# A change to a kernel

A Trainium2 kernel in raw Bass. Each change is traced through the code before it is run; then its result is given, and at the end why.

## The inputs

From the reference program:

~~~python
kernel_name = 'mk_adaln_d2_jaxref_r8_ff32f7'
~~~

The reference program's inputs, by name, type and shape:

~~~text
L0_attn_x: float32 [1, 1024, 512]
L0_attn_Wq: float32 [512, 512]
L0_attn_Wk: float32 [128, 512]
L0_attn_Wv: float32 [128, 512]
L0_attn_Wo: float32 [512, 512]
L0_ffn_gate_w: float32 [512, 8]
L0_ffn_up_w: float32 [512, 1024]
L0_ffn_down_w: float32 [1024, 512]
L0_ffn_fc1_w: float32 [512, 256]
L0_ffn_fc2_w: float32 [256, 512]
L0_ffn_expert_w: float32 [256, 256]
L0_ffn_ln_gamma: float32 [512]
L0_ffn_ln_beta: float32 [512]
L0_c: float32 [1, 512]
L0_wmod: float32 [512, 3072]
L1_attn_w_down: float32 [128, 512]
L1_attn_b_down: float32 [128]
L1_attn_w_up: float32 [512, 128]
L1_attn_b_up: float32 [512]
L1_attn_gate1: float32 []
L1_attn_hy_in_w: float32 [552, 128]
L1_attn_hy_conv_w: float32 [288, 1, 7]
L1_attn_hy_conv_b: float32 [288]
L1_attn_hy_dt_bias: float32 [4]
L1_attn_hy_A_log: float32 [4]
L1_attn_hy_D: float32 [4]
L1_attn_hy_fcD_w: float32 [4, 256]
L1_attn_hy_norm_w: float32 [256]
L1_attn_hy_out_w: float32 [128, 256]
L1_ffn_w1: float32 [1376, 512]
L1_ffn_w3: float32 [1376, 512]
L1_ffn_w2: float32 [512, 1376]
L1_ffn_lora_A1: float32 [16, 512]
L1_ffn_lora_B1: float32 [1376, 16]
L1_ffn_lora_A3: float32 [16, 512]
L1_ffn_lora_B3: float32 [1376, 16]
L1_ffn_lora_A2: float32 [16, 1376]
L1_ffn_lora_B2: float32 [512, 16]
L1_c: float32 [1, 512]
L1_wmod: float32 [512, 3072]
~~~

## The kernel

This version passes the check below. Parts that the changes do not touch are left out, as marked.

~~~python
from contextlib import ExitStack
import concourse.bass as bass
from concourse import mybir
F32 = mybir.dt.float32
F32R = mybir.dt.float32r
I32 = mybir.dt.int32
BF16 = mybir.dt.bfloat16
ALU = mybir.AluOpType
ACT = mybir.ActivationFunctionType
AXX = mybir.AxisListType.X
P = 128
T = 1024
D = 512
NT = T // P
KC = D // P
# ... lines 16 to 20 left out
HID0, LAT, NE = 1024, 256, 8
HC0 = HID0 // P
# ... lines 23 to 30 left out
HT_W, ACT_W, WR_W = 0, 8192, 8192 + 22528
X_B = SB0 + 4 * AR_WORDS
XN_B = X_B + 16384
RAW_B = XN_B + 8192
# ... lines 35 to 39 left out
class Order:
# ... lines 41 to 43 left out
    def add(self, name):
        assert name not in self.at, name
        self.at[name] = (self.n, 0)
        self.n += 1
# ... lines 48 to 51 left out
    def before(self, name, turn=0):
        base, per = self.at[name]
        return base + turn * per if per else base
# ... lines 55 to 59 left out
    def add(self, name, bank=None):
        assert name not in self.at, name
        if bank is None:
            bank = self.next
            self.next = (self.next + 1) % 8
        self.at[name] = (bank, self.count[bank], 0)
        self.count[bank] += 1
# ... lines 67 to 77 left out
    def get(self, name, turn=0):
        b, c, per = self.at[name]
        return b, (c + turn * per if per else c)
MIXER = [("mid", 0, 0), ("in", 0, 0), ("fd", 0, 0), ("ln", 0, 1), ("mid", 0, 1), ("out", 0, 0), ("in", 0, 1),
         ("scale", 0, 0), ("fd", 0, 1), ("in", 1, 0), ("out", 0, 1), ("fd", 1, 0), ("scale", 0, 1), ("in", 1, 1),
         ("lora", 0, 0), ("out", 1, 0), ("fd", 1, 1), ("scale", 1, 0), ("out", 1, 1), ("up", 0, 0), ("scale", 1, 1),
         ("up", 0, 1), ("up", 1, 0), ("up", 1, 1)]
# ... lines 85 to 87 left out
MIXER_DVE = [("fd", 0, 0), ("rows", 0, 0), ("dg", 0, 0), ("scale", 0, 0), ("fd", 0, 1), ("centred", 0, 0),
             ("centred", 0, 1), ("dg", 0, 1), ("fd", 1, 0), ("scale", 0, 1), ("rest", 0, 0), ("merge", 0, 0),
             ("rest", 0, 1), ("dg", 1, 0), ("fd", 1, 1), ("scale", 1, 0), ("dg", 1, 1), ("up", 0, 0), ("scale", 1, 1),
             ("up", 0, 1), ("up", 1, 0), ("up", 1, 1)]
# ... lines 92 to 98 left out
def plan():
    banks, pieces, prods = Banks(), Order(), Order()
    banks.add("mod0", bank=0)
    banks.add("mod0T", bank=1)
    for c in range(KC):
        banks.add(("ln", 0, 0, c), bank=2 + c)
    banks.add(("k", 0), bank=6)
    for c in range(KC):
        banks.add(("ln", 0, 1, c), bank=c)
    for name, b in ((("q", 0, 0), 7), (("k", 1), 4), (("q", 0, 1), 5), (("v", 0), 6), (("v", 1), 7), (("q", 1, 0), 4),
                    (("q", 1, 1), 5), (("q", 2, 0), 6), (("q", 2, 1), 7), (("vT", 0), 4), (("vT", 1), 5),
                    (("q", 3, 0), 6), (("q", 3, 1), 7)):
        banks.add(name, bank=b)
    banks.attn = list(banks.count)
    banks.add("modT")
    for hf in range(2):
        for c in range(KC):
            banks.add(("aT", hf, c))
    def turned(L, hf):
        for c in range(KC):
# ... lines 119 to 124 stand in the diff
        banks.add(("gate", hf))
        for m in range(2):
# ... lines 127 to 137 stand in the diff
        if t == 6:
            turned(2, 0)
    for kind, y, hf in MIXER:
        if kind == "ln":
            turned(2, 1)
        elif kind == "mid":
            banks.add(("mid", hf))
        elif kind == "in":
            for m in range(2):
                banks.add(("xs", y, hf, m))
            for m in range(2):
                banks.add(("z", y, hf, m))
        elif kind == "fd":
            for m in range(2):
                banks.add(("fd", y, hf, m))
        elif kind == "out":
            banks.add(("hout", y, hf))
            banks.add(("ssq", y, hf))
# ... lines 156 to 161 left out
        elif kind == "up":
# ... lines 163 to 165 left out
    for hf in range(2):
# ... lines 167 to 174 left out
    banks.loop([x for j in range(2) for x in
                [("lora", "L", j), ("lora3", "L", j), ("h1", "L", j, 0), ("h3", "L", j, 0),
                 ("h1", "L", j, 1), ("h3", "L", j, 1)]], HC1 // 2 - 1)
    for k in range(W2_AHEAD):
        banks.add(("lora2", k))
    for hf in range(2):
        banks.add(("h1", "E", 0, hf))
        banks.add(("h3", "E", 0, hf))
    for q in range(2):
        for t in range(4):
            banks.add(("down", q, t), bank=4 * q + t)
# ... lines 186 to 188 left out
    for k in range(2):
        pieces.add(("wqkv", k))
    for k in range(2):
        pieces.add(("wo", k))
    pieces.add("fc1")
    pieces.add("gate")
    pieces.add("expert")
    pieces.add("fc2")
    pieces.loop([("up", 0), ("down", 0), ("up", 1), ("down", 1)], HC0 // 2)
    pieces.add("hout")
    pieces.add("wup")
    for c in range(3):
        pieces.add(("w13", c))
    pieces.loop([("w13", "L", 0), ("w13", "L", 1)], HC1 // 2 - 1)
    base = pieces.at[("w13", 0)][0]
    pieces.at[("w13", "even")] = (base + 2, 2)
    pieces.at[("w13", "last")] = (base + HC1 - 1, 0)
    for k in range(W2_PIECES):
        pieces.add(("w2", k))
    prods.loop([("up", j, hf) for j in range(2) for hf in range(2)], HC0 // 2)
    for hf in range(2):
# ... lines 210 to 212 left out
    for hf in range(2):
        prods.add(("g", "E", 0, hf))
    return banks, pieces, prods
def width(i, kh):
    return min(P * (i + 1), 512) if kh == 0 else P * (i - 3)
def score_units():
    units = []
    for i in range(NT):
# ... lines 221 to 226 left out
LATER = next(s for s, (i, _, _, _) in enumerate(SUNITS) if i >= NT // 2)
# ... lines 228 to 265 left out
ROUNDS = NT + 1
def transposed_units():
    units = []
    for r in range(ROUNDS):
        for p in range(4):
            if r <= p:
                units.append((r, p))
            else:
                i = NT - 1 - p
                units.append((i, i) if r == p + 1 else (r - p - 2, i))
    return units
def strip(i):
    return min(i, NT - 1 - i)
def att_slot(i):
    return i if i < 4 else NT + 3 - i
# ... lines 281 to 286 left out
for i in range(NT):
    assert sorted(j for j, k in TUNITS if k == i) == list(range(i + 1))
FIRST_J = [next(j for j, k in TUNITS if k == i) for i in range(NT)]
LAST_J = [[j for j, k in TUNITS if k == i][-1] for i in range(NT)]
DIAG = [[k for k in range(4 * r, 4 * r + 4) if TUNITS[k][0] == TUNITS[k][1]] for r in range(ROUNDS)]
DIAGS_TO = [sum(len(DIAG[q]) for q in range(r + 1)) for r in range(ROUNDS)]
assert DIAGS_TO[-1] == NT
POOL_MASKED = 1
def masks_by_gpsimd(n, r):
    return NT * (n - POOL_MASKED) + DIAGS_TO[r]
def adaln_two_blocks(nc, a, out):
    banks, pieces, prods = plan()
    with ExitStack() as ctx:
# ... lines 300 to 321 left out
        K = 256
        hT = [ar(HT_W, KC, T), ar(HT_W + KC * T, KC, T)]
        x = at("x", [P, NT, D], F32, X_B)
        xnb = at("xnb", [P, 4, D], F32, XN_B)
        raw = at("raw", [P, 2, 1024], F32, RAW_B)
# ... lines 327 to 329 left out
        vtok = at("vtok", [P, NT, P], F32, ACT_B + 81920)
        wkv = at("wkv", [P, KC, 2 * P], F32, ACT_B + 64 * 1024)
        vr = at("vr", [P, NT, 32], F32, ACT_B + 81920 + 4096)
# ... lines 333 to 349 left out
        att = at("att", [P, NT, D], F32, WR_B + 16 * 1024)
# ... lines 351 to 357 left out
        aTr = [ar(ACT_W, KC, T), ar(ACT_W + 16 * K, KC, T)]
        u = [ar(ACT_W, HC0, T), ar(ACT_W + 32 * K, HC0, T)]
# ... lines 360 to 362 left out
        WexT = [ar(ACT_W + 84 * K, 2, LAT), ar(ACT_W + 86 * K, 2, LAT)]
# ... lines 364 to 368 left out
        Wd0 = [ar(WR_W, HC0, D), ar(WR_W + 16 * K, HC0, D)]
        Wf2 = [ar(WR_W + 32 * K, 2, D), ar(WR_W + 36 * K, 2, D)]
# ... lines 371 to 387 left out
        rt = at("rt", [P, NT, D], F32, WR_B + 16 * 1024)
# ... lines 389 to 401 left out
        ident = at("ident", [P, P], F32)
# ... lines 403 to 423 left out
        mxp = at("mxp", [P, 2, G, NT], F32)
        nm = at("nm", [P, G * NT], F32)
        rec = at("rec", [P, 2, G, 4], F32)
        top = at("top", [P, NT, 8], F32)
        s2 = at("s2", [P, NT], F32)
# ... lines 429 to 433 left out
        ps = ctx.enter_context(nc.psum_tensor("ps", [P, 8, 512], F32))
# ... lines 435 to 438 left out
        full_b = [sem(f"bank{b}_full") for b in range(8)]
        read_b = [sem(f"bank{b}_read") for b in range(8)]
        raw_in = [sem(f"raw{s}_loaded") for s in range(2)]
        piece_done, piece_scaled = sem("piece_split"), sem("piece_scaled")
# ... lines 443 to 478 left out
        pr_first, pr_hi, pr_lo = sem("factor_ready"), sem("product_hi_ready"), sem("product_lo_ready")
# ... lines 480 to 492 left out
        def filled(eng, job, turn=0):
            b, n = banks.get(job, turn)
            eng.wait_ge(full_b[b], n + 1)
            return b
        def evacuated(eng, job, turn=0):
            b, n = banks.get(job, turn)
            eng.wait_ge(read_b[b], n + 1)
        def bank_of(eng, job, turn=0):
            b, n = banks.get(job, turn)
            if not (isinstance(n, int) and n == 0):
                eng.wait_ge(read_b[b], n)
            return b
        def piece_slot(name):
            return pieces.at[name][0] % 2
        def raw_loaded(eng, name, turn=0):
            base, per = pieces.at[name]
            eng.wait_ge(raw_in[base % 2], 16 * (base // 2 + 1) + (8 * per * turn if per else 0))
            return base % 2
        def weights(eng, name, turn=0):
            eng.wait_ge(piece_done, pieces.before(name, turn) + 1)
# ... lines 513 to 546 left out
        def _(sp):
            def load_piece(name, src, cols_, turn=0):
                n = pieces.before(name, turn)
                s = piece_slot(name)
                if not (isinstance(n, int) and n < 2):
                    sp.wait_ge(piece_done, n - 1)
                sp.dma_start(raw[:, s, 0:cols_], src).then_inc(raw_in[s], 16)
# ... lines 554 to 558 left out
            sp.dma_start(ident[:, :], a["ident"]).then_inc(ident_in, 16)
# ... lines 560 to 629 left out
            for k in range(2):
                load_piece(("wo", k), a["wo"][:, 1024 * k:1024 * (k + 1)], 1024)
            load_piece("fc1", a["fc1"], 1024)
            load_piece("gate", a["gate"], KC * NE)
            load_piece("expert", a["expert"], 2 * LAT)
            load_piece("fc2", a["fc2"], 1024)
# ... lines 636 to 639 left out
            with sp.Fori(0, HC0 // 2) as i:
                for j in range(2):
                    for kind in ("up", "down"):
                        load_piece((kind, j), a[kind][bass.ds(2 * i + j, 1)].rearrange("o p n -> (o p) n"), D, i)
            filled(sp, ("up", 1, 1), HC0 // 2 - 1)
# ... lines 645 to 647 left out
            filled(sp, ("routed", NT - 1))
# ... lines 649 to 656 left out
            weights(sp, "wup")
# ... lines 658 to 670 left out
            sp.wait_ge(r_ready, NT)
# ... lines 672 to 678 left out
            for t in range(NT):
                evacuated(sp, ("down", t // 4, t % 4))
                sp.dma_start(out[t * P:(t + 1) * P, :], x[:, t, :]).then_inc(out_done, 16)
            sp.wait_ge(out_done, 16 * NT)
        @block.tensor
        def _(pe):
            def mm(outp, lhs, rhs, start, stop):
                return nc.tensor.matmul(outp, lhs, rhs, start=start, stop=stop, skip_group_check=True)
            def mm3(outp, lhs, rhs, start, stop):
                mm(outp, lhs[0], rhs[0], start, False)
                mm(outp, lhs[0], rhs[1], False, False)
                return mm(outp, lhs[1], rhs[0], False, stop)
            def hilo(pair, f):
                return f(pair[0]), f(pair[1])
            def ln_turn(L, hf):
                pe.wait_ge(ln_xn, 8 * L + 4 * hf + 4)
                for c in range(KC):
                    b = bank_of(pe, ("ln", L, hf, c))
                    for t in range(4):
                        last = nc.tensor.transpose(ps[:, b, t * P:(t + 1) * P], xnb[:, t, c * P:(c + 1) * P],
                                                   ident[:, :])
                    last.then_inc(full_b[b], 1)
# ... lines 701 to 714 left out
            b = bank_of(pe, "mod0")
# ... lines 716 to 720 left out
            last.then_inc(full_b[b], 1)
            evacuated(pe, "mod0")
            pe.wait_ge(ident_in, 16)
            b = bank_of(pe, "mod0T")
            for k in range(2):
                last = nc.tensor.transpose(ps[:, b, k * P:(k + 1) * P], full[:, 0, k * P:(k + 1) * P], ident[:, :])
            last.then_inc(full_b[b], 1)
            ln_turn(0, 0)
            def project(name, hf, w, fresh=False, chunks=range(KC)):
                b = bank_of(pe, name) if chunks[0] == 0 else banks.get(name)[0]
                for kc in chunks:
                    if fresh:
                        evacuated(pe, ("ln", 0, hf, kc))
                    last = mm(ps[:, b, :], w[:, kc, :], h0T[:, kc, tok[hf]], kc == 0, kc == KC - 1)
                if chunks[-1] == KC - 1:
                    last.then_inc(full_b[b], 1)
# ... lines 737 to 742 left out
            def values_turn(hf):
                evacuated(pe, ("v", hf))
                b = bank_of(pe, ("vT", hf))
                for t in range(4):
                    last = nc.tensor.transpose(ps[:, b, tl(t)], full[:, hf, tl(t)], ident[:, :])
                last.then_inc(full_b[b], 1)
# ... lines 749 to 756 left out
            def s_unit(h, s):
# ... lines 758 to 760 left out
                before = slots_before(h, s)
                if before >= 2:
                    pe.wait_ge(s_read, before - 1)
# ... lines 764 to 773 left out
            def max_turn(h):
                pe.wait_ge(s_read, slots_before(h, NS) - 1)
                pe.wait_ge(nm_ready, h + 1)
                nc.tensor.transpose(ps[0:32, 0, 0:P], nm[:, :], ident[:, :]).then_inc(s_full, 1)
# ... lines 778 to 810 left out
            def ctx_turn(n, at):
                for b in range(2):
                    pe.wait_ge(s_read, at + b - 1)
                    pe.wait_ge(o_copied, 2 * n + b + 1)
                    for g in range(G):
                        last = nc.tensor.transpose(ps[:, 2 * b, tl(g)], ot[:, b, tl(g)], ident[:, :])
# ... lines 817 to 871 left out
            b = bank_of(pe, "modT")
            nc.tensor.transpose(ps[:, b, 0:40], full[0:40, 1, 0:P], ident[0:40, 0:40]).then_inc(full_b[b], 1)
            pe.wait_ge(s_read, ctx_at(NKV - 1) + 2)
            for hf in range(2):
                for c in range(KC):
                    b = bank_of(pe, ("aT", hf, c))
                    for t in range(4):
                        last = nc.tensor.transpose(ps[:, b, tl(t)], att[:, att_slot(4 * hf + t), c * P:(c + 1) * P], ident[:, :])
                    last.then_inc(full_b[b], 1)
            weights(pe, ("wo", 1))
            for t in range(NT):
                b = bank_of(pe, ("wo", t))
                if t == 0:
                    for kc in range(KC):
                        pe.wait_ge(sp_hi, kc + 1)
                        mm(ps[:, b, :], aTr[0][:, kc, tl(t)], Wo[0][:, kc, :], kc == 0, False)
                        mm(ps[:, b, :], aTr[0][:, kc, tl(t)], Wo[1][:, kc, :], False, False)
                    for kc in range(KC):
                        evacuated(pe, ("aT", 0, kc))
                        last = mm(ps[:, b, :], aTr[1][:, kc, tl(t)], Wo[0][:, kc, :], False, kc == KC - 1)
                    last.then_inc(full_b[b], 1)
                    continue
                if t == 4:
                    for c in range(KC):
                        evacuated(pe, ("aT", 1, c))
                for kc in range(KC):
# ... lines 898 to 903 stand in the diff
                weights(pe, "gate")
                b = bank_of(pe, ("gate", hf))
                first_after_ln(1, hf, ps[0:NE, b, :], Wg).then_inc(full_b[b], 1)
                for m in range(2):
                    b = bank_of(pe, ("fc1", hf, m))
                    for kc in range(KC):
                        last = mm3(ps[:, b, :], hilo(Wf1, lambda w: w[:, m, kc, :]),
                                   hilo(hT, lambda h: h[:, kc, tok[hf]]), kc == 0, kc == KC - 1)
# ... lines 912 to 924 stand in the diff
            for t in range(NT):
                last = nc.tensor.transpose(ps[:, b, NE * t:NE * t + NE], lg[:, tl(t)], ident[0:NE, 0:NE])
            last.then_inc(full_b[b], 1)
            with pe.Fori(0, HC0 // 2) as i:
                for j in range(2):
                    weights(pe, ("up", j), i)
                    for hf in range(2):
                        b = bank_of(pe, ("up", j, hf), i)
                        for kc in range(KC):
# ... lines 934 to 962 stand in the diff
                               kc == 0, kc == 1)
                last.then_inc(full_b[b], 1)
                if t == 6:
                    ln_turn(2, 0)
            def lora(name, c, turn=0):
                for which, (kind, o) in enumerate((("lora", 0), ("lora3", HC1 * P))):
                    b = bank_of(pe, (kind, *name), turn)
                    for kc in range(KC):
                        last = mm(ps[:, b, kc * P:(kc + 1) * P],
                                  Ast[:, 512 * which + kc * P:512 * which + (kc + 1) * P],
                                  Bst[:, bass.ds(o + c * P, P)], True, True)
                    last.then_inc(full_b[b], 1)
            for kind, y, hf in MIXER:
                src = midf if y == 0 else hof
                if kind == "ln":
                    ln_turn(2, 1)
                elif kind == "mid":
                    pe.wait_ge(mixw_in, 48)
                    b = bank_of(pe, ("mid", hf))
                    for kc in range(KC):
                        evacuated(pe, ("ln", 2, hf, kc))
                        last = mm(ps[:, b, :], Wdn[:, kc, :], h2T[:, kc, tok[hf]], kc == 0, kc == KC - 1)
                    last.then_inc(full_b[b], 1)
                elif kind == "in":
                    if y == 0:
                        evacuated(pe, ("mid", hf))
                    else:
                        pe.wait_ge(ho_ready, hf + 1)
                    for job, m0 in (("xs", 2), ("z", 0)):
                        for m in range(2):
                            b = bank_of(pe, (job, y, hf, m))
                            mm(ps[:, b, :], Whi[:, m0 + m, :], src[:, tok[hf]], True, True).then_inc(full_b[b], 1)
                elif kind == "fd":
                    for m in range(2):
                        evacuated(pe, ("xs", y, hf, m))
                    for m in range(2):
                        b = bank_of(pe, ("fd", y, hf, m))
                        for kc in range(2):
                            last = mm(ps[:, b, :], Wfd[:, kc, m, :], xs[:, kc, tok[hf]], kc == 0, kc == 1)
                        last.then_inc(full_b[b], 1)
                elif kind == "out":
                    weights(pe, "hout")
                    b = bank_of(pe, ("hout", y, hf))
# ... lines 1006 to 1008 left out
                    last.then_inc(full_b[b], 1)
                    pe.wait_ge(sq_ready, 4 * y + 2 * hf + 2)
                    b = bank_of(pe, ("ssq", y, hf))
# ... lines 1012 to 1014 left out
                    last.then_inc(full_b[b], 1)
                elif kind == "scale":
                    pe.wait_ge(dg_ready, 2 * y + hf + 1)
                    b = bank_of(pe, ("rbc", y, hf))
                    mm(ps[:, b, :], ones[:, :], dg[:, :, :].rearrange("p t n -> p (t n)"), True, True)\
                        .then_inc(full_b[b], 1)
# ... lines 1021 to 1024 left out
                elif kind == "up":
                    weights(pe, "wup")
                    pe.wait_ge(ho_ready, 2 + y + 1)
                    for t in (4 * y + 2 * hf, 4 * y + 2 * hf + 1):
                        b = bank_of(pe, ("wup", t))
                        mm(ps[:, b, :], hof[:, tl(t)], Wuo[:, :], True, True).then_inc(full_b[b], 1)
            def gated(name, piece, slot, halves=(0, 1), turn=0, fresh=False, whiches=(0, 1)):
                weights(pe, piece, turn)
                for hf in halves:
                    for which in whiches:
                        kind = ("h1", "h3")[which]
                        b = bank_of(pe, (kind, *name, hf), turn)
                        if fresh and which == 0:
                            first_after_ln(3, hf, ps[:, b, :], [w[:, 0, :, :] for w in W13[slot]]).then_inc(full_b[b], 1)
                            continue
                        for kc in range(KC):
                            last = mm3(ps[:, b, :], hilo(W13[slot], lambda w: w[:, which, kc, :]),
                                       hilo(hT, lambda h: h[:, kc, tok[hf]]), kc == 0, kc == KC - 1)
                        last.then_inc(full_b[b], 1)
            def lora2(c):
                b = bank_of(pe, ("lora2", c))
                mm(ps[:, b, :], Ast[:, 1024 + c * P:1024 + (c + 1) * P], Bst[:, 2 * HC1 * P:2 * HC1 * P + D], True, True)\
                    .then_inc(full_b[b], 1)
# ... lines 1048 to 1063 left out
            def down(q, c, t):
                b = bank_of(pe, ("down", q, t)) if c == 0 else banks.get(("down", q, t))[0]
                last = mm3(ps[:, b, :], hilo(gT, lambda h: h[:, c, tl(4 * q + t)]), W2[c], c == 0, c == HC1 - 1)
                if c == HC1 - 1:
                    last.then_inc(full_b[b], 1)
            for k in range(W2_AHEAD, W2_AHEAD + 4):
                lora2(k)
            for q in range(1):
                for c in range(HC1):
                    if W2_AHEAD + 4 + c < HC1:
                        lora2(W2_AHEAD + 4 + c)
                    if c in (0, HC1 - 1):
                        pe.wait_ge(pr_lo, 2 * HC0 + 2 * (HC1 - 1 if c == 0 else HC1))
                    weights(pe, ("w2", c // 2))
                    for t in range(4):
                        down(0, c, t)
            for t in range(4):
                for c in range(HC1):
                    down(1, c, t)
        @block.scalar
        def _(act):
# ... lines 1085 to 1097 left out
            def split_hi(job, dst):
                b = filled(act, job)
                A(dst, ps[:, b, :], ACT.Copy).then_inc(sp_hi, 1)
# ... lines 1101 to 1108 left out
            def sort_queries(k):
                s = raw_loaded(act, ("wqkv", k))
                for c in range(2):
                    ins = A(wq[:, 2 * k + c, :].rearrange("p (n g d) -> p g n d", n=NKV, g=G),
                            raw[:, s, c * D:(c + 1) * D].rearrange("p (g n d) -> p g n d", g=G, n=NKV),
                            ACT.Copy).then_inc(wq_sorted, 1)
                act.wait_ge(wq_sorted, 2 * k + 2)
                nc.scalar.sem_inc(piece_done, 1)
# ... lines 1117 to 1119 left out
            def queries_out(c, hf):
                b = filled(act, ("q", c, hf))
                A(qraw[c - 1][:, tok[hf]], ps[:, b, :], ACT.Copy).then_inc(read_b[b], 1)
                evacuated(act, ("q", c, hf))
                nc.scalar.sem_inc(q_raw, 1)
# ... lines 1125 to 1130 left out
            evacuated(act, "mod0T")
# ... lines 1132 to 1151 left out
                queries_out(3, hf)
            def copy_ctx(n):
                act.wait_ge(pv_done, n * ROUNDS + ROUNDS)
                if n:
                    act.wait_ge(s_full, ctx_at(n - 1) + 2)
                for b in range(2):
                    A(ot[:, b, :], ps[:, 6 + b, :], ACT.Copy).then_inc(o_copied, 1)
            def head_body(n):
                for k in range(NTU):
                    if k == 2 and n:
                        copy_ctx(n - 1)
                    act.wait_ge(t_full, n * NTU + k + 1)
                    if k >= PRING or n:
                        act.wait_ge(pv_done, n * ROUNDS + (k - PRING) // 4 + 1)
                    A(pr[:, k % PRING, :], ps[:, 4 + k % 2, :], ACT.Exp, scale=float(DH) ** -0.5).then_inc(exp_done, 1)
            for n in range(NKV):
                head_body(n)
            copy_ctx(NKV - 1)
# ... lines 1170 to 1184 stand in the diff
                b = filled(act, name, i)
                A(full[:, s, :], ps[:, b, :], ACT.Relu).then_inc(pr_first, 1)
                evacuated(act, name, i)
                A(u[0][:, bass.ds(2 * i + j, 1), tok[hf]].rearrange("p o n -> p (o n)"), xnb[:, s, :], ACT.Copy)\
                    .then_inc(pr_hi, 1)
            def down_hi(i, j):
                s = raw_loaded(act, ("down", j), i)
                A(Wd0[0][:, bass.ds(2 * i + j, 1), :].rearrange("p o n -> p (o n)"), raw[:, s, 0:D], ACT.Copy)\
                    .then_inc(dn_hi, 1)
            def up_turn(i, more):
                for j in range(2):
                    if j == 0:
                        down_hi(i, 1)
                    elif more:
                        down_hi(i + 1, 0)
                    for hf in range(2):
                        relu_unit(i, j, hf)
            ln_split(act, 1, 1)
            down_hi(0, 0)
# ... lines 1204 to 1212 stand in the diff
                    for c in range(KC):
                        ln_second(0, c)
                if t >= 2:
                    act.wait_ge(y_var, t - 1)
                b = filled(act, ("routed", t))
                A(full[:, t % 2, :], ps[:, b, :], ACT.Copy, scale=s2[:, t:t + 1]).then_inc(read_b[b], 1)
            def load_table(kind, k):
                A(unused[:, k:k + 1], eps[:, :], kind)
            def w13_hi(piece, slot, job, turn=0):
                evacuated(act, job, turn)
                A(W13[slot][0][:, :, :, :].rearrange("p a c n -> p (a c n)"), raw[:, piece_slot(piece), :], ACT.Copy)\
                    .then_inc(w_hi, 1)
            def squares(y, hf):
                for m in range(2):
                    act.wait_ge(yz_ready, 4 * y + 2 * hf + m + 1)
                    if y == 1:
                        filled(act, ("ssq", 0, hf))
# ... lines 1230 to 1232 left out
            for kind, y, hf in MIXER_ACT:
# ... lines 1234 to 1255 left out
                elif kind == "out":
# ... lines 1257 to 1262 left out
                    evacuated(act, ("hout", y, hf))
                    nc.scalar.sem_inc(hor_ready, 1)
# ... lines 1265 to 1269 left out
                    nc.scalar.sem_inc(read_b[b], 1)
# ... lines 1271 to 1283 left out
            def gate_hi(i, name, c, hf):
                s = prods.at[("g", *name, hf)][0] % 2
                evacuated(act, ("h3", *name, hf), i)
# ... lines 1287 to 1309 left out
            def w2_hi(c):
                act.wait_ge(w2_scaled, c + 1)
                A(W2[c][0], raw[:, piece_slot(("w2", c // 2)), D * (c % 2):D * (c % 2) + D], ACT.Copy).then_inc(w_hi, 1)
# ... lines 1313 to 1321 left out
        def _(dve):
# ... lines 1323 to 1338 left out
            def ln_norm(L, hf, tiles=range(4)):
                dve.wait_ge(ln_rstd, 2 * L + hf + 1)
                if 2 * L + hf:
                    before = divmod(2 * L + hf - 1, 2)
                    if before[0] in SPLIT_LNS:
                        ln_split(dve, *before)
                    else:
                        filled(dve, ("ln", *before, KC - 1))
# ... lines 1347 to 1349 left out
            def ln_full(L, hf):
# ... lines 1351 to 1361 left out
                for c in range(1, KC, 2):
                    evacuated(dve, ("ln", L, hf, c))
                    V.tensor_tensor(hT[1][:, c, tok[hf]], turned_chunk(L, hf, c), hT[0][:, c, tok[hf]].bitcast(F32),
                                    ALU.subtract).then_inc(ln_lo_v, 1)
            def split_lo(order_n, job, hi, dst):
                dve.wait_ge(sp_hi, order_n + 1)
                b = banks.get(job)[0]
                V.tensor_tensor(dst, ps[:, b, :], hi.bitcast(F32), ALU.subtract).then_inc(read_b[b], 1)
# ... lines 1370 to 1388 left out
            def first_modulation():
                dve.wait_ge(ident_in, 16)
                V.tensor_copy(identb[:, :], ident[:, :]).then_inc(k_ones, 1)
# ... lines 1392 to 1402 left out
            def rope_end(n):
                evacuated(dve, ("q", 0, n // 2) if n % 2 else ("k", n // 2))
# ... lines 1405 to 1496 left out
            dve.wait_ge(maxp_init, 1)
            def swap_queries(c):
                dve.wait_ge(q_raw, 2 * c)
                for half in range(2):
                    V.stream_shuffle(qsw[c - 1][:, tok[half]], qraw[c - 1][:, tok[half]], swap).then_inc(sw_done, 1)
            for s in range(NS):
                s_unit(0, s)
                if s in (8, 14):
                    swap_queries(1 + (8, 14).index(s))
            evacuated(dve, ("vT", 1))
            maxima(0)
            for s in range(AHEAD):
                s_unit(1, s)
            swap_queries(3)
            for n in range(NKV - 1):
                head_body(n, True, n < NKV - 2, n > 0)
            dve.wait_ge(ga_in, 16)
# ... lines 1514 to 1535 stand in the diff
                if t % 4 == 3:
                    evacuated(dve, ("wo", t))
                    ln_stat(t // 4, 3)
                    ln_finish(1, t // 4)
                if t == 3:
                    dve.wait_ge(lpart_out, 48)
                    ln_norm(1, 0)
                if t == 5:
                    ln_full(1, 0)
            ln_norm(1, 1)
# ... lines 1546 to 1556 stand in the diff
            ins.then_inc(read_b[b], 1)
            evacuated(dve, "gateT")
            V.tensor_tensor(s2[:, :], top[:, :, 0], top[:, :, 1], ALU.add).then_inc(s_top, 1)
            dve.wait_ge(ffbc_in, 48)
            link(floor_gate(gb0[:, :], gb0t[:, :]))
            link(V.tensor_tensor(bb[:, :], bb[:, :], gb0[:, :], ALU.mult))
            V.tensor_tensor(gg[:, :], gg[:, :], gb0[:, :], ALU.mult).then_inc(gg_ready, 1)
            with dve.Fori(0, HC0 // 2) as i:
                for j in range(2):
                    for hf in range(2):
                        name = ("up", j, hf)
                        k = prods.before(name, i)
                        s = prods.at[name][0] % 2
                        dve.wait_ge(pr_first, k + 1)
                        b = banks.at[name][0]
                        V.tensor_tensor(xnb[:, s, :], ps[:, b, :], full[:, s, :], ALU.mult).then_inc(read_b[b], 1)
                        dve.wait_ge(pr_hi, k + 1)
                        c = bass.ds(2 * i + j, 1)
# ... lines 1575 to 1583 stand in the diff
                link(V.tensor_scalar(yb[:, s, :], yb[:, s, :], ymv[:, s, 0:1], yrs[:, s, :], ALU.subtract, ALU.mult))
                link(V.tensor_tensor(yb[:, s, :], yb[:, s, :], gg[:, :], ALU.mult))
                dve.wait_ge(bb_added, t + 1)
                V.tensor_tensor(x[:, t, :], x[:, t, :], yb[:, s, :], ALU.add).then_inc(x_mlp, 1)
            dve.wait_ge(gg_ready, 1)
            for t in range(NT + 1):
                if t < NT:
                    s = t % 2
                    evacuated(dve, ("routed", t))
                    b = filled(dve, ("shared", t))
                    if t >= 2:
                        dve.wait_ge(x_mlp, t - 1)
                    V.tensor_tensor(yb[:, s, :], ps[:, b, :], full[:, s, :], ALU.add).then_inc(read_b[b], 1)
                    evacuated(dve, ("shared", t))
                    link(V.bn_stats(yst[:, s, :], yb[:, s, :]))
                    link(V.bn_aggr(ymv[:, s, :], yst[:, s, :]))
                    V.tensor_scalar(yve[:, s, :], ymv[:, s, 1:2], EPS, None, ALU.add).then_inc(y_var, 1)
                if t:
# ... lines 1602 to 1611 left out
            dve.wait_ge(x_mlp, NT)
# ... lines 1613 to 1615 left out
            def merge(piece, jobs, turn=0):
                s = raw_loaded(dve, piece, turn)
                for which, job in enumerate(jobs):
                    b = filled(dve, job, turn)
                    r = raw[:, s, 512 * which:512 * which + 512]
# ... lines 1621 to 1629 left out
            for kind, y, hf in MIXER_DVE:
# ... lines 1631 to 1641 left out
                elif kind == "fd":
                    for m in range(2):
# ... lines 1644 to 1649 left out
                        evacuated(dve, ("z", y, hf, m))
                        evacuated(dve, ("fd", y, hf, m))
# ... lines 1652 to 1656 left out
                elif kind == "dg":
# ... lines 1658 to 1660 left out
                    V.tensor_tensor(dg[:, :, :], ident[:, :].unsqueeze(1).to_broadcast([P, 4, P]),
                                    hrs[:, :].unsqueeze(2).to_broadcast([P, 4, P]), ALU.mult).then_inc(dg_ready, 1)
                elif kind == "scale":
# ... lines 1664 to 1666 left out
                    if y == 0:
                        V.tensor_tensor(o, ps[:, b, :], hor[:, tok[hf]], ALU.mult).then_inc(ho_ready, 1)
                        dve.wait_ge(ho_ready, hf + 1)
                        nc.vector.sem_inc(read_b[b], 1)
                    else:
                        filled(dve, ("z", 1, hf, 1))
                        V.tensor_tensor(o, ps[:, b, :], hor[:, tok[hf]], ALU.mult).then_inc(read_b[b], 1)
                        evacuated(dve, ("rbc", y, hf))
# ... lines 1675 to 1679 left out
                elif kind == "up":
                    for t in (4 * y + 2 * hf, 4 * y + 2 * hf + 1):
                        add_x(("wup", t), t, x[:, t, :])
                        if t % 4:
                            evacuated(dve, ("wup", t - 1))
                            ln_stat(y, t % 4 - 1)
                    if hf:
                        evacuated(dve, ("wup", t))
# ... lines 1688 to 1697 left out
            def gate_unit(i, name, c, halves=(0, 1)):
                for hf in halves:
                    pn = ("g", *name, hf)
                    k = prods.before(pn, i)
                    s = prods.at[pn][0] % 2
                    evacuated(dve, ("h1", *name, hf), i)
# ... lines 1704 to 1706 left out
                    V.tensor_tensor(gT[1][:, bass.ds(c, 1), tok[hf]].rearrange("p o n -> p (o n)"), xnb[:, s, :],
                                    gT[0][:, bass.ds(c, 1), tok[hf]].rearrange("p o n -> p (o n)").bitcast(F32),
                                    ALU.subtract).then_inc(pr_lo, 1)
# ... lines 1710 to 1721 left out
            def merge2(c):
                s = raw_loaded(dve, ("w2", c // 2))
                b = filled(dve, ("lora2", c))
                r = raw[:, s, D * (c % 2):D * (c % 2) + D]
                V.scalar_tensor_tensor(out=r, in0=ps[:, b, :], scalar=2.0, in1=r, op0=ALU.mult, op1=ALU.add)\
                    .then_inc(read_b[b], 1)
                evacuated(dve, ("lora2", c))
# ... lines 1729 to 1734 left out
            for q in range(2):
                for t in range(4):
                    add_x(("down", q, t), 4 * q + t, x[:, 4 * q + t, :])
        @block.gpsimd
        def _(pool):
# ... lines 1740 to 1744 left out
            def split(name, n, hi, lo, turn=0, loaded=False, last=True, at=0):
                s = piece_slot(name)
                if not loaded:
                    base, per = pieces.at[name]
                    wait_before(raw_in[s], 16 * (base // 2 + 1) + (8 * per * turn if per else 0))
                r = raw[:, s, at:at + n]
                link(tscopy(hi, r))
                ins = nc.gpsimd.tensor_tensor(lo, r, hi.bitcast(F32), ALU.subtract)
                if last:
                    ins.then_inc(piece_done, 1)
            count = nc.gpsimd.alloc_register("count_waited_for")
            def wait_before(sem_, value):
                if isinstance(value, int):
# ... lines 1758 to 1770 left out
            def ln_lo_(L, hf):
                for c in range(0, KC, 2):
                    evacuated(pool, ("ln", L, hf, c))
                    nc.gpsimd.tensor_tensor(hT[1][:, c, tok[hf]], turned_chunk(L, hf, c), hT[0][:, c, tok[hf]].bitcast(F32),
                                            ALU.subtract).then_inc(ln_lo_g, 1)
# ... lines 1776 to 1849 left out
            evacuated(pool, ("vT", 0))
            evacuated(pool, ("vT", 1))
# ... lines 1852 to 1859 left out
            pool.wait_ge(lraw_in, 16)
            link(tscopy(lpart[:, 0, :], lraw[:, :]))
            link(nc.gpsimd.tensor_tensor(lraw[:, :], lraw[:, :], lpart[:, 0, :], ALU.subtract))
            link(tscopy(lpart[:, 1, :], lraw[:, :]))
            nc.gpsimd.tensor_tensor(lpart[:, 2, :], lraw[:, :], lpart[:, 1, :], ALU.subtract).then_inc(lpart_ready, 1)
            for n in range(2, NKV):
                head_pool(n)
            for j in range(KC):
                k, half = divmod(j, 2)
                if j == 0:
                    pool.wait_ge(ga_ready, 1)
                    pool.wait_ge(q_out, 48)
                if half == 0:
                    raw_loaded(pool, ("wo", k))
                r = raw[:, piece_slot(("wo", k)), D * half:D * half + D]
                link(nc.gpsimd.tensor_tensor(r, r, gabc[:, :], ALU.mult))
                split(("wo", k), D, Wo[0][:, j, :], Wo[1][:, j, :], loaded=True, last=half == 1, at=D * half)
# ... lines 1877 to 1908 stand in the diff
            for t in range(NT):
                nc.gpsimd.tensor_tensor(x[:, t, :], x[:, t, :], bb[:, :], ALU.add).then_inc(bb_added, 1)
                pool.wait_ge(y_var, t + 1)
                nc.gpsimd.tensor_tensor(yrs[:, t % 2, :], yve[:, t % 2, :], mh[:, 0:1], ALU.pow).then_inc(y_rstd, 1)
                if t == 4:
                    rstd(2, 0)
            rstd(2, 1)
            def rest(t):
                pool.wait_ge(rn_ready, t + 1)
                nc.gpsimd.tensor_tensor(x[:, t, :], x[:, t, :], Bbc[:, :], ALU.add).then_inc(xb_ready, 1)
            def w13_lo(slot, name, k):
                pool.wait_ge(w_hi, k + 1)
                nc.gpsimd.tensor_tensor(W13[slot][1].rearrange("p a b c -> p (a b c)"), raw[:, piece_slot(name), :],
                                        W13[slot][0].rearrange("p a b c -> p (a b c)").bitcast(F32),
                                        ALU.subtract).then_inc(piece_done, 1)
            raw_loaded(pool, "hout")
            s = piece_slot("hout")
            for k in range(2):
                ins = nc.gpsimd.tensor_scalar(Who[:, k, :], raw[:, s, P * k:P * k + P], cols[:, C_NW + k:C_NW + k + 1], 0.0,
# ... lines 1928 to 1930 left out
            ins.then_inc(piece_done, 1)
            for kind, y, hf in MIXER_POOL:
# ... lines 1933 to 1941 left out
                elif kind == "wup":
                    raw_loaded(pool, "wup")
                    pool.wait_ge(rows_ready, 1)
                    nc.gpsimd.tensor_tensor(Wuo[:, :], raw[:, piece_slot("wup"), 0:D], t36[:, :], ALU.mult)\
                        .then_inc(piece_done, 1)
# ... lines 1947 to 1952 left out
            ln_lo_(3, 0)
            ln_lo_(3, 1)
# ... lines 1955 to 1958 left out
            for c in range(HC1):
                pool.wait_ge(w_hi, HC1 + c + 1)
                ins = nc.gpsimd.tensor_tensor(W2[c][1], raw[:, piece_slot(("w2", c // 2)), D * (c % 2):D * (c % 2) + D],
                                              W2[c][0].bitcast(F32), ALU.subtract)
                if c % 2 or c == HC1 - 1:
                    ins.then_inc(piece_done, 1)
# ... lines 1965 to 1977 left out
def _layout(np, i):
# ... lines 1979 to 1986 left out
    d["wo"] = chunks(g("L0_attn_Wo").T)
    d["cos"], d["sin"] = _rope(np)
    d["ident"] = np.eye(P, dtype=np.float32)
# ... lines 1990 to 2005 left out
    d["fc1"] = c(outchunks(g("L0_ffn_fc1_w")).transpose(1, 0, 2)).reshape(P, -1)
    d["gate"] = chunks(g("L0_ffn_gate_w"))
    d["expert"] = chunks(g("L0_ffn_expert_w"))
    d["fc2"] = chunks(g("L0_ffn_fc2_w"))
    d["up"] = outchunks(g("L0_ffn_up_w"))
    d["down"] = g("L0_ffn_down_w").reshape(HC0, P, D)
# ... lines 2012 to 2044 left out
~~~

## The check

Each version is built for the chip and then run in the instruction-level simulator with its race detector on. The run must end, and the outputs must be finite and agree with the reference within bounds. A version can fail by a data race, a semaphore race, a deadlock, NaN or inf, wrong values, a read of memory that it has not written, or a refusal by the build. The simulator fills memory that was never written with NaN and refuses most reads of bytes that still belong to an earlier tile.

## Change 1, to the kernel above

~~~diff
--- before.py
+++ after.py
@@ -119,6 +119,8 @@
             banks.add(("ln", L, hf, c))
     for t in range(NT):
         banks.add(("wo", t))
+        if t == 1:
+            banks.add("expertT")
         if t == 5:
             turned(1, 0)
     for hf in range(2):
@@ -127,11 +129,10 @@
             banks.add(("fc1", hf, m))
         if hf == 0:
             turned(1, 1)
-            banks.add("expertT")
+            for kc in range(2):
+                banks.add(("routed_w", kc))
     banks.add("gateT")
     banks.loop([("up", j, hf) for j in range(2) for hf in range(2)], HC0 // 2)
-    for kc in range(2):
-        banks.add(("routed_w", kc))
     for t in range(NT):
         banks.add(("shared", t))
         banks.add(("routed", t))
@@ -898,6 +899,14 @@
                     last = mm3(ps[:, b, :], hilo(aTr, lambda h: h[:, kc, tl(t)]), hilo(Wo, lambda w: w[:, kc, :]),
                                kc == 0, kc == KC - 1)
                 last.then_inc(full_b[b], 1)
+                if t == 1:
+                    s = raw_loaded(pe, "expert")
+                    b = bank_of(pe, "expertT")
+                    for m in range(2):
+                        for kc in range(2):
+                            last = nc.tensor.transpose(ps[:, b, LAT * m + P * kc:LAT * m + P * kc + P],
+                                                       raw[:, s, LAT * kc + P * m:LAT * kc + P * m + P], ident[:, :])
+                    last.then_inc(full_b[b], 1)
                 if t == 5:
                     ln_turn(1, 0)
             for hf in range(2):
@@ -912,13 +921,14 @@
                     last.then_inc(full_b[b], 1)
                 if hf == 0:
                     ln_turn(1, 1)
-                    s = raw_loaded(pe, "expert")
-                    b = bank_of(pe, "expertT")
-                    for m in range(2):
-                        for kc in range(2):
-                            last = nc.tensor.transpose(ps[:, b, LAT * m + P * kc:LAT * m + P * kc + P],
-                                                       raw[:, s, LAT * kc + P * m:LAT * kc + P * m + P], ident[:, :])
-                    last.then_inc(full_b[b], 1)
+                    evacuated(pe, "expertT")
+                    weights(pe, "fc2")
+                    for kc in range(2):
+                        b = bank_of(pe, ("routed_w", kc))
+                        for m in range(2):
+                            last = mm3(ps[:, b, :], hilo(WexT, lambda w: w[:, m, kc * P:(kc + 1) * P]),
+                                       hilo(Wf2, lambda w: w[:, m, :]), m == 0, m == 1)
+                        last.then_inc(full_b[b], 1)
             evacuated(pe, ("gate", 0))
             evacuated(pe, ("gate", 1))
             b = bank_of(pe, "gateT")
@@ -934,29 +944,24 @@
                             last = mm3(ps[:, b, :], hilo(Wup[j], lambda w: w[:, kc, :]),
                                        hilo(hT, lambda h: h[:, kc, tok[hf]]), kc == 0, kc == KC - 1)
                         last.then_inc(full_b[b], 1)
-            evacuated(pe, "expertT")
-            weights(pe, "fc2")
-            for kc in range(2):
-                b = bank_of(pe, ("routed_w", kc))
-                for m in range(2):
-                    last = mm3(ps[:, b, :], hilo(WexT, lambda w: w[:, m, kc * P:(kc + 1) * P]), hilo(Wf2, lambda w: w[:, m, :]),
-                               m == 0, m == 1)
-                last.then_inc(full_b[b], 1)
-            for hf in range(2):
-                for m in range(2):
-                    evacuated(pe, ("fc1", hf, m))
-            pe.wait_ge(pr_lo, 2 * HC0)
+            pe.wait_ge(pr_lo, 2 * HC0 - 2)
             for t in range(NT):
                 if t == 0:
-                    weights(pe, ("down", 1), HC0 // 2 - 1)
+                    weights(pe, ("down", 0), HC0 // 2 - 1)
                 b = bank_of(pe, ("shared", t))
                 for kc in range(HC0):
+                    if t == 0 and kc == HC0 - 1:
+                        weights(pe, ("down", 1), HC0 // 2 - 1)
+                        pe.wait_ge(pr_lo, 2 * HC0)
                     last = mm3(ps[:, b, :], hilo(u, lambda h: h[:, kc, tl(t)]), hilo(Wd0, lambda w: w[:, kc, :]),
                                kc == 0, kc == HC0 - 1)
                 last.then_inc(full_b[b], 1)
                 if t == 0:
                     for kc in range(2):
                         evacuated(pe, ("routed_w", kc))
+                if t % 4 == 0:
+                    for m in range(2):
+                        evacuated(pe, ("fc1", t // 4, m))
                 b = bank_of(pe, ("routed", t))
                 for kc in range(2):
                     last = mm3(ps[:, b, :], hilo(lat, lambda h: h[:, kc, tl(t)]), hilo(Wf2, lambda w: w[:, kc, :]),
@@ -1170,15 +1175,19 @@
             for hf in range(2):
                 for c in range(KC):
                     split_hi(("aT", hf, c), aTr[0][:, c, tok[hf]])
+            split_hi("expertT", WexT[0].rearrange("p a b -> p (a b)"))
             evacuated(act, "modT")
             for hf in range(2):
                 for c in range(KC):
                     ln_full_hi(1, hf, c, modc[:, 8 + c:9 + c], modc[:, 4 + c:5 + c])
+                if hf:
+                    filled(act, ("routed_w", 1))
+                    for kc in range(2):
+                        split_hi(("routed_w", kc), Wf2[0][:, kc, :])
                 b = filled(act, ("gate", hf))
                 A(lg[:, tok[hf]], ps[0:NE, b, :], ACT.Copy).then_inc(read_b[b], 1)
                 for m in range(2):
                     split_hi(("fc1", hf, m), lat[0][:, m, tok[hf]])
-            split_hi("expertT", WexT[0].rearrange("p a b -> p (a b)"))
             def relu_unit(i, j, hf):
                 name = ("up", j, hf)
                 s = prods.at[name][0] % 2
@@ -1204,9 +1213,6 @@
             with act.Fori(0, HC0 // 2 - 1) as i:
                 up_turn(i, True)
             up_turn(HC0 // 2 - 1, False)
-            filled(act, ("routed_w", 1))
-            for kc in range(2):
-                split_hi(("routed_w", kc), Wf2[0][:, kc, :])
             act.wait_ge(s_top, 1)
             for t in range(NT):
                 if t == NT - 1:
@@ -1514,22 +1520,25 @@
             floor_gate(gabc[:, :], gtmp[:, :]).then_inc(ga_ready, 1)
             head_body(NKV - 1, False, False, True)
             ctx_norm(NKV - 1)
+            for c in range(KC):
+                split_lo(c, ("aT", 0, c), aTr[0][:, c, tok[0]], aTr[1][:, c, tok[0]])
             b = filled(dve, "modT")
             link(V.tensor_copy(modc[:, :], ps[:, b, 0:40]))
             for c0 in (8, 20):
                 link(V.tensor_scalar(modc[:, c0:c0 + 4], modc[:, c0:c0 + 4], 1.0, None, ALU.add))
             V.tensor_scalar(modc[:, 32:36], modc[:, 32:36], 1.0, None, ALU.add).then_inc(read_b[b], 1)
-            n = 0
-            for hf in range(2):
-                for c in range(KC):
-                    split_lo(n, ("aT", hf, c), aTr[0][:, c, tok[hf]], aTr[1][:, c, tok[hf]])
-                    n += 1
+            for c in range(KC):
+                split_lo(KC + c, ("aT", 1, c), aTr[0][:, c, tok[1]], aTr[1][:, c, tok[1]])
+            n = 2 * KC
             def add_x(job, t, other):
                 b = filled(dve, job)
                 V.tensor_tensor(x[:, t, :], ps[:, b, :], other, ALU.add).then_inc(read_b[b], 1)
                 return job
             for t in range(NT):
                 add_x(("wo", t), t, x[:, t, :])
+                if t == 1:
+                    split_lo(n, "expertT", *(w.rearrange("p a b -> p (a b)") for w in WexT))
+                    n += 1
                 if t % 4:
                     evacuated(dve, ("wo", t - 1))
                     ln_stat(t // 4, t % 4 - 1)
@@ -1546,11 +1555,12 @@
             for hf in range(2):
                 if hf:
                     ln_full(1, 1)
+                    for kc in range(2):
+                        split_lo(n, ("routed_w", kc), Wf2[0][:, kc, :], Wf2[1][:, kc, :])
+                        n += 1
                 for m in range(2):
                     split_lo(n, ("fc1", hf, m), lat[0][:, m, tok[hf]], lat[1][:, m, tok[hf]])
                     n += 1
-            split_lo(n, "expertT", *(w.rearrange("p a b -> p (a b)") for w in WexT))
-            n += 1
             b = filled(dve, "gateT")
             for t in range(NT):
                 ins = V.max(top[:, t, :], ps[:, b, NE * t:NE * t + NE])
@@ -1575,9 +1585,6 @@
                         V.tensor_tensor(u[1][:, c, tok[hf]].rearrange("p o n -> p (o n)"), xnb[:, s, :],
                                         u[0][:, c, tok[hf]].rearrange("p o n -> p (o n)").bitcast(F32),
                                         ALU.subtract).then_inc(pr_lo, 1)
-            for kc in range(2):
-                split_lo(n, ("routed_w", kc), Wf2[0][:, kc, :], Wf2[1][:, kc, :])
-                n += 1
             def mlp_norm(t):
                 s = t % 2
                 dve.wait_ge(y_rstd, t + 1)
@@ -1877,32 +1884,35 @@
             split("fc1", 1024, Wf1[0].rearrange("p a b c -> p (a b c)"), Wf1[1].rearrange("p a b c -> p (a b c)"))
             pool.wait_ge(s_read, ctx_at(NKV - 1) + 2)
             split("gate", KC * NE, Wg[0].rearrange("p a b -> p (a b)"), Wg[1].rearrange("p a b -> p (a b)"))
+            filled(pool, "expertT")
+            nc.gpsimd.sem_inc(piece_done, 1)
             rstd(1, 0)
             ln_lo_(1, 0)
+            filled(pool, ("wo", NT - 1))
+            split("fc2", 1024, Wf2[0].rearrange("p a b -> p (a b)"), Wf2[1].rearrange("p a b -> p (a b)"))
             rstd(1, 1)
-            ln_lo_(1, 1)
-            filled(pool, "expertT")
-            nc.gpsimd.sem_inc(piece_done, 1)
-            def up_pieces(turn, j):
-                c = 2 * turn + j
-                if not (isinstance(turn, int) and turn == 0):
-                    filled(pool, ("up", j, 1), turn - 1)
+            def up_split(turn, j):
                 split(("up", j), D, Wup[j][0].rearrange("p a b -> p (a b)"), Wup[j][1].rearrange("p a b -> p (a b)"),
                       turn)
-                if isinstance(turn, int) and turn == 0:
-                    filled(pool, ("fc1", 1, 1))
+            def down_lo(turn, j):
+                c = 2 * turn + j
                 pool.wait_ge(dn_hi, c + 1)
                 nc.gpsimd.tensor_tensor(Wd0[1][:, bass.ds(c, 1), :].rearrange("p o n -> p (o n)"),
                                         raw[:, piece_slot(("down", j)), 0:D],
                                         Wd0[0][:, bass.ds(c, 1), :].rearrange("p o n -> p (o n)").bitcast(F32),
                                         ALU.subtract).then_inc(piece_done, 1)
-            split("fc2", 1024, Wf2[0].rearrange("p a b -> p (a b)"), Wf2[1].rearrange("p a b -> p (a b)"))
-            for j in range(2):
-                up_pieces(0, j)
+            up_split(0, 0)
+            ln_lo_(1, 1)
+            filled(pool, ("fc1", 1, 1))
+            down_lo(0, 0)
+            up_split(0, 1)
+            down_lo(0, 1)
             with pool.Fori(0, HC0 // 2 - 1) as i:
                 chain.enter(i, 2)
                 for j in range(2):
-                    up_pieces(i + 1, j)
+                    filled(pool, ("up", j, 1), i)
+                    up_split(i + 1, j)
+                    down_lo(i + 1, j)
             chain.leave(HC0 // 2 - 1)
             pool.wait_ge(gg_ready, 1)
             pool.wait_ge(ln_xn, 16)
~~~

### Trace

1. Hunks in order.
- plan: `expertT` follows `("wo",1)`; `routed_w` 0,1 follow `turned(1,1)`.
- PE: the expert transposes move into the wo loop at t=1. The `routed_w` matmuls follow `ln_turn(1,1)`. The waits before `shared` are split and the `fc1` waits go to t=0,4.
- ACT: `split_hi("expertT")` follows the aT splits; `split_hi(routed_w)` sits at hf=1; both touch `sp_hi`, `WexT[0]`, `Wf2[0]`.
- DVE: aT hf 0 `split_lo` precedes modT; `expertT` at t=1; `routed_w` after `ln_full(1,1)`.
- Pool: the expert `piece_done` increment comes earlier, then `filled(pool,("wo",7))` and the fc2 split; up/down are reordered.

2. Banks. All earlier jobs name their bank, so `next`=0 at modT. modT 0; aT(0,c) 1-4; aT(1,c) 5,6,7,0; wo0 1; wo1 2; expertT 3; wo2 4; wo3 5; wo4 6; wo5 7; ln(1,0,c) 0-3; wo6 4; wo7 5; gate0 6; fc1(0,m) 7,0; ln(1,1,c) 1-4; routed_w 5,6; gate1 7; fc1(1,m) 0,1; gateT 2. The same jobs precede `shared`, so later banks are unchanged. `Banks.loop` is left out. The loop starts at 3 instead of 2 and makes 16 jobs; DVE uses `banks.at[name][0]` as a fixed bank.

3. Is each bank read in plan order, so that `read_b` counts hold? Bank 3: aT(0,2), expertT, ln(1,0,3). PE fills expertT after `bank_of` sees aT(0,2) read, and ln(1,0,3) waits for the expertT `split_lo`. Bank 5: aT(1,0), wo3, wo7, routed_w0. Bank 6: aT(1,1), wo4, gate0 (read by ACT), routed_w1. Bank 0: DVE now reads modT after aT(0,*) and before aT(1,3), matching the plan. Every fill is gated by `bank_of`.

4. `sp_hi` order. ACT: aT 1-8, expertT 9, fc1(0,m) 10,11, routed_w 12,13, fc1(1,m) 14,15. DVE: n=0..7 aT, n=8 expertT (waits 9), n=9,10 fc1(0,m), n=11,12 routed_w, n=13,14 fc1(1,m). The two sequences agree.

5. `piece_done` order. Pieces: wqkv 0,1; wo 2,3; fc1 4; gate 5; expert 6; fc2 7; up0 8, down0 9, up1 10, down1 11. Pool increments for fc1 (5), gate (6), expert (7), fc2 (8), `up_split(0,0)` (9), `down_lo(0,0)` (10), `up_split(0,1)` (11), `down_lo(0,1)` (12), which is piece order. The expert increment is a `sem_inc` after `filled(pool,"expertT")`. It previously stood after `rstd` and `ln_lo_`; it now directly follows the gate split's `then_inc(piece_done, 1)`. Can it land before the gate subtract completes, so that value 6 is met by the wrong increment? SP loads expert (n=6) after `piece_done>=5`, which is the fc1 split, not gate. PE then transposes, so expertT full does not depend on the gate subtract, and no wait stands between that subtract and the `sem_inc`. The Trainium skill, "PSUM — Partial Sum Buffer", states that sequencer instructions wait only for dispatch of earlier engine instructions.

6. Following that question. In the passing code every standalone `sem_inc` is preceded by a wait on the engine's own earlier work: `act.wait_ge(wq_sorted, ...)` in `sort_queries`, `evacuated(act, ...)` in `queries_out`. The old expert increment had `rstd(1,0)`, `ln_lo_(1,0)`, `rstd(1,1)`, `ln_lo_(1,1)` before it, and PE filled expertT after `weights(pe,"gate")`. So `filled(pool,"expertT")` implied `piece_done>=6` already, with the gate increment landed. Now expertT is filled at wo t=1, and PE's `weights(pe,"gate")` comes only after the wo loop. The chain from the gate increment to the expert increment is gone.

7. Waiters on value 6. `weights(pe,"gate")` waits `piece_done>=6` before reading `Wg`. `load_piece("fc2")` has n=7, waits `piece_done>=6`, and writes raw slot 1, the slot gate (5 % 2 = 1) occupies. If the `sem_inc` fires while `tensor_tensor(lo, r, hi...)` of gate is in flight, value 6 is met by the expert increment, and the fc2 DMA may overwrite slot 1 while Pool reads it. Timing: Pool waits `s_read` for `ctx_at(NKV-1)+2` before the gate split, and PE waits for the same value before eight aT turns, wo0 and wo1. The 32-column gate split is tiny, so it finishes long before expertT fills. In time the gate increment therefore lands first, and it is ordered on the same queue by program order only. No semaphore edge proves it. One indirect edge was sought: PE's `weights(pe,("wo",1))` needs only 4, and the expert load only 5; neither reaches gate.

8. Deadlock check. ACT at `split_hi("expertT")` needs PE t=1, which needs DVE aT(0,*) reads, wo1 and bank 3 free; none needs later ACT work. ACT's `evacuated(act,"modT")` follows, and DVE has read modT by then. Pool's `filled(("wo",7))` needs PE past `ln_turn(1,0)`, which needs `rstd(1,0)`, already issued. PE's routed_w needs `weights(pe,"fc2")`=8, with Pool's fc2 split before `rstd(1,1)`, and wo7 read on DVE. ACT's `filled(routed_w,1)` needs gate0 read, done at hf=0. `up_split(0,0)` needs its load after value 7. `down_lo(0,0)` needs `down_hi(0,0)` after `ln_split(act,1,1)`, which follows `ln_lo_(1,1)`. No cycle appears.

9. Aliasing. `Wf2` sits at WR byte 32 KiB to 40 KiB; `att` covers WR 16-32 KiB and was consumed before wo7. `Wo` and `Wf1` positions are left out; `filled(pool,("wo",7))` covers `Wo` reads. `WexT` at ACT 84-88 KiB overlaps `vr` (81920+4096 = 84 KiB, 1 KiB) and lies beyond `vtok`. ACT writes it after the aT fills, which follow PE's last `s_read` wait after attention. ACT overwrites `Wf2[0]` only after `filled(act,("routed_w",1))`, when both groups have finished reading. The address of `Wup` is left out, and `up_split(0,0)` now comes earlier.

10. Shared waits. `pr_lo` counts 4 per turn, 16 in total. `2*HC0-2`=14 covers u chunks 0-6 in both halves, and kc=7 waits for 16. `("down",0)` at turn 3 is piece 9+12=21, chunk 6, waiting 22; chunk 7 waits `("down",1)`=24. At t=0 `routed` waits fc1(0,m) and both routed_w; at t=4 it waits fc1(1,m). These cover `lat` and `Wf2` by token half.

11. Weighing. Counts, banks and the shared waits close, and no cycle exists. The open point is steps 5-7: the old causal path through `weights(pe,"gate")` is removed, and the expert `sem_inc` is unordered against the gate split's completion increment on `piece_done`. The wait for value 6 in `load_piece("fc2")` can be met by either increment. The values would likely come out right in time, but the fault is structural and met at the wait itself, before the derived race on raw slot 1. The forecast is a semaphore race, with a data race on slot 1 second.

Verdict before the run: it fails with a semaphore race (chance of passing: 30 in 100).

### Result

The version failed with a semaphore race.

~~~text
SemaphoreRace: Pool (I-7556) increments semaphore 118:piece_split from 6 to 7 and is not ordered after SP (I-372)'s wait for it >= 6, which can be met by Pool (I-7554) (incremented it to 6) and also by this update: on hardware the wait may pass after either.
~~~

## Trying a fix

Step 5 found it, with the chain lost in step 6: Pool I-7554 is the gate split's increment to 6, I-7556 the expert `sem_inc` to 7, and SP I-372 the fc2 load's wait for 6. The `sem_inc` needs a wait for the gate increment before it.

~~~diff
--- before.py
+++ after.py
@@ -1886,4 +1886,5 @@
             split("gate", KC * NE, Wg[0].rearrange("p a b -> p (a b)"), Wg[1].rearrange("p a b -> p (a b)"))
             filled(pool, "expertT")
+            weights(pool, "gate")
             nc.gpsimd.sem_inc(piece_done, 1)
             rstd(1, 0)
~~~

`weights(pool, "gate")` waits for `piece_done` at 6, which only the completed gate subtract supplies, so the increment to 7 comes after every increment that SP's wait counted. The awaited work is earlier on Pool, so no deadlock arises and no count changes. The remaining risk is a hidden fault in the earlier uses of `WexT`, `Wf2` or `Wup`, whose neighbours are partly left out; the traced banks and counts favour a pass. Chance of passing: 77 in 100.

The patched version passed the check.

The pass confirms that the added wait for 6 orders the expert `sem_inc` after the gate increment. It does not test the chip, where the patched version was not run. The patch cures the fault and keeps every move of the change; Pool now also waits for its own gate subtract before going on. `weights(pe, "gate")` before PE's expert transposes would restore the old path, but would hold PE there.

## Why change 1 failed

The rule comes from the message: an increment that a wait for a count did not count, but that could also meet it, must be ordered after that wait or after the increments it counted. In the passing kernel PE filled `expertT` after `weights(pe, "gate")`, so `filled(pool, "expertT")` gave the second order.

A chip could be harmed if the bare increment landed first: the fc2 DMA could overwrite slot 1 while Pool reads it. That needs the gate subtract to be still unfinished when Pool has seen `expertT` full; not run.

The trace in hindsight. The cause was reached, and steps 5 to 7 decided it. One number in step 2 is false: 33 jobs without a named bank precede the loop in the passing kernel and 35 after the change, so the loop starts at bank 3 instead of 1, not instead of 2; nothing later rests on it. Step 5's "no wait stands between" holds only for a wait on the subtract, since `filled(pool, "expertT")` does stand there. Step 8's deadlock argument needs only that DVE's read of modT awaits no later ACT work, which holds. Step 2 rested on the left-out `Banks.loop`, step 9 on the left-out positions of `Wo`, `Wf1` and `Wup`; step 6's claim about every standalone `sem_inc` cannot be checked throughout, because the lines before ACT's `nc.scalar.sem_inc(read_b[b], 1)` are left out, and step 7's timing was an estimate. The patched version passes, which settles the doubts of steps 2 and 9 and step 8's deadlock question for the simulator, but not step 7's timing on a chip. The data race on raw slot 1 that step 11 put second would follow from the same wait; no run reported it.

To carry over. When a change moves the producer that a wait before a bare `sem_inc` depends on, list each wait on that semaphore for a lower value, and check that the `sem_inc` is still ordered after that wait or after the increments that it counts. A `then_inc` on a compute instruction issued earlier on the same engine is one of those increments, and program order alone does not show that it has landed.
